# A change to a kernel

A Trainium2 kernel in raw Bass. Each change is traced through the code before it is run; then its result is given, and at the end why.

## The inputs

From the reference program:

~~~python
kernel_name = 'mk_gnn_resnorm_d4_gnn_r8_53d14e'
~~~

The reference program's inputs, by name, type and shape:

~~~text
x: float32 [12500, 64]
src: int32 [200000]
dst: int32 [200000]
edge_attr_32: float32 [200000, 32]
edge_type_32: int32 [200000]
L0_gnn_W1_l: float32 [64, 64]
L0_gnn_b1: float32 [64]
L0_gnn_W1_r: float32 [64, 64]
L0_gnn_W2_l: float32 [64, 64]
L0_gnn_b2: float32 [64]
L0_gnn_W2_r: float32 [64, 64]
L2_gnn_relation_emb: float32 [32, 64]
L2_gnn_W: float32 [128, 64]
L3_gnn_W1: float32 [96, 64]
L3_gnn_b1: float32 [64]
L3_gnn_W2: float32 [64, 64]
L3_gnn_b2: float32 [64]
~~~

## The kernel

This version passes the check below. Parts that the changes do not touch are left out, as marked.

~~~python
from contextlib import ExitStack
import concourse.bass as bass
from concourse import mybir
ALU = mybir.AluOpType
ACT = mybir.ActivationFunctionType
AX = mybir.AxisListType.X
F32 = mybir.dt.float32
I32 = mybir.dt.int32
BF16 = mybir.dt.bfloat16
P = 128
NODES = 12500
EDGES = 200000
D = 64
EA = 32
REL = 32
# ... lines 16 to 18 left out
G = 7
J = 1568
JG = J // G
T = (P * J + 99 * (P - 1)) // P
TG = T // G
# ... lines 24 to 30 left out
assert T == 1666 and T % (2 * G) == 0 and J % (2 * G) == 0
assert J < PACK and J * (PACK + 1) < 1 << 24 and PAIRS % UP == 0
class Chain:
    def __init__(self, eng, sem):
        self.eng, self.sem, self.n, self.loop = eng, sem, 0, 0
    def inc(self, ins):
        ins.then_inc(self.sem, 1)
        self.n += 1
        return self.n
    def wait_for(self, n):
        self.eng.wait_ge(self.sem, self.loop + n)
    def wait(self):
        self.eng.wait_ge(self.sem, self.loop + self.n)
    def link(self, ins):
        self.inc(ins)
# ... lines 46 to 52 left out
def build(nc, A, out):
    with ExitStack() as ctx:
        def sb(name, shape, dt=F32):
            return ctx.enter_context(nc.sbuf_tensor(name, shape, dt))
        def sem(name):
            return ctx.enter_context(nc.semaphore(name))
        def dram(name, shape, dt=F32):
            return nc.dram_tensor(name, shape, dt, kind="Internal").ap()
        NA = NB * D
        nodes12 = sb("nodes12", [P, 2 * NA])
# ... lines 63 to 69 stand in the diff
        ident = sb("ident", [P, P])
        ident16 = sb("ident16", [P, P], BF16)
# ... lines 72 to 77 stand in the diff
        counts2 = sb("counts2", [P, PAIRS])
        pair_no = sb("pair_no", [P, UP])
        S = [sb(f"S{h}", [P, G * P]) for h in range(2)]
        ST = [sb(f"ST{h}", [P, G * P]) for h in range(2)]
        M = [sb(f"M{h}", [P, G * 96]) for h in range(2)]
        GP = G * P
        ST16 = [ST[k // 2][:].bitcast(BF16)[:, (k % 2) * GP:(k % 2 + 1) * GP] for k in range(4)]
        def slots(array):
            s16 = [array[:, 2 * GP:4 * GP].bitcast(BF16)[:, k * GP:(k + 1) * GP] for k in range(4)]
            return [S[0][:], S[1][:], array[:, 0:GP], array[:, GP:2 * GP]], s16, array[:, 4 * GP:NA]
        M2 = [sb(f"M2{h}", [P, G * 65]) for h in range(2)]
        nidx = [sb(f"nidx{h}", [P, G], I32) for h in range(4)]
        ps = [ctx.enter_context(nc.psum_tensor(f"ps{i}", [P, 512], F32)) for i in range(8)]
        rec_d = dram("rec_d", [P * T, 2 + EA])
        rec_s = dram("rec_s", [P * T, 3])
# ... lines 93 to 110 left out
        def pool_wait(pool, s, v):
            pool.wait_ge(s, v)
            pool.sem_inc(s_nop, 1)
        with nc.Block() as block:
            @block.gpsimd
            def _(pool):
                nc.gpsimd.iota(iota_n[:], pattern=[[1, P]], base=0, channel_multiplier=0,
                               allow_small_or_imprecise_dtypes=True).then_inc(s_const, 1)
                nc.gpsimd.memset(ident[:], 0.0).then_inc(s_const, 1)
# ... lines 120 to 122 left out
                nc.gpsimd.affine_select(out=ident[:], in_=ident[:], compare_op=ALU.not_equal, fill=1.0,
# ... lines 124 to 136 left out
        def rank(o):
            W, PW, rec = width[o], pay_width[o], recs[o]
            near_in, far_in = (A["dst"], A["src"]) if o == "d" else (A["src"], A["dst"])
            nearI, farI, relI = view(0, 0).bitcast(I32), view(0, 1).bitcast(I32), view(0, 2).bitcast(I32)
            pair, mask, scan, pos = view(1, 0), view(1, 1), view(1, 2), view(1, 3)
            weight, first, odd = view(0, 0), view(0, 1), view(0, 2)
            packed, low, high, step_up = (S[1][:, 64 * k:64 * k + PAIRS] for k in range(4))
# ... lines 144 to 146 left out
            iota_t = cmp = nodes[2][:, 2 * J:2 * J + T]
# ... lines 148 to 165 left out
            def pool(pl):
                pl.wait_ge(s_v, v0 + 1)
                nc.gpsimd.iota(iota_t, pattern=[[1, T]], base=0, channel_multiplier=0,
                               allow_small_or_imprecise_dtypes=True).then_inc(s_pe, 1)
            def vector(dve):
# ... lines 171 to 185 left out
                c.inc(nc.vector.tensor_scalar(weight, odd, PACK - 1.0, 1.0, ALU.mult, ALU.add))
# ... lines 187 to 190 left out
                c.link(nc.vector.scalar_tensor_tensor(out=scan, in0=scan, scalar=float(NB), in1=mask,
                                                      op0=ALU.mult, op1=ALU.add))
# ... lines 193 to 195 left out
                c.link(nc.vector.tensor_copy(pair_no[:], iota_n[:, 0:UP]))
                with dve.Fori(0, PAIRS // UP, 1) as i:
                    c.enter(i, 5 * UP + 1)
                    for j in range(UP):
# ... lines 200 to 202 left out
                        c.link(nc.vector.tensor_tensor_scan(scan, ones[:, 0:1].to_broadcast([P, J]), mask, zero,
                                                            ALU.mult, ALU.add))
                        c.inc(nc.vector.tensor_scalar(counts2[:, bass.ds(i * UP + j, 1)], scan[:, J - 1:J], 0.0, None,
                                                      ALU.add))
                        c.link(nc.vector.scalar_tensor_tensor(out=mask, in0=pair, scalar=number, in1=scan,
                                                              op0=ALU.is_equal, op1=ALU.mult))
                        c.link(nc.vector.tensor_tensor(pos, pos, mask, ALU.add))
                    c.link(nc.vector.tensor_scalar(pair_no[:], pair_no[:], float(UP), None, ALU.add))
# ... lines 211 to 221 left out
                c.link(nc.vector.tensor_scalar(totI, ps[0][0:NB, 0:1], float(P - 1), None, ALU.add))
# ... lines 223 to 228 left out
                c.link(nc.vector.tensor_scalar(S[0][0:NB, 0:NB], ident[0:NB, 0:NB], small[0:NB, 4:5], float(P),
# ... lines 230 to 232 left out
                c.inc(nc.vector.tensor_scalar(base[:], ps[2][:, 0:NB], -1.0, None, ALU.add))
                for q in range(7):
                    row = tblk[o].rearrange("p (g w) -> p g w", w=8)[:, 34 * q:34 * q + 34, 0:G]
                    src = ps[3 + q // 2][0:1, (q % 2) * 256:(q % 2) * 256 + 238].rearrange("p (g w) -> p g w", w=G)
                    c.inc(nc.vector.tensor_scalar(row, src, -1.0, None, ALU.add))
# ... lines 238 to 244 left out
                c.inc(nc.vector.tensor_tensor(pos, scan, mask, ALU.add))
# ... lines 246 to 248 left out
                c.link(nc.vector.tensor_copy(pair_no[:], iota_n[:, 0:UP]))
                with dve.Fori(0, PAIRS // UP, 1) as i:
                    c.enter(i, 3 * UP + 1)
                    for j in range(UP):
                        q = bass.ds(i * UP + j, 1)
                        c.link(nc.vector.tensor_scalar(first, odd, step_up[:, q], low[:, q], ALU.mult, ALU.add))
                        c.link(nc.vector.scalar_tensor_tensor(out=mask, in0=pair, scalar=pair_no[:, j:j + 1], in1=first,
                                                              op0=ALU.is_equal, op1=ALU.mult))
                        c.link(nc.vector.tensor_tensor(pos, pos, mask, ALU.add))
                    c.link(nc.vector.tensor_scalar(pair_no[:], pair_no[:], float(UP), None, ALU.add))
# ... lines 259 to 264 left out
                c.link(nc.vector.scalar_tensor_tensor(out=scan, in0=mask, scalar=float(T), in1=scan,
                                                      op0=ALU.mult, op1=ALU.add))
                c.link(nc.vector.tensor_copy(posI, scan))
                vn[0] = c.n
            def tensor(pe):
# ... lines 270 to 276 left out
                nc.tensor.matmul(ps[2][:, 0:NB], ones[0:NB, :], S[0][0:NB, 0:NB], start=True, stop=False)
                nc.tensor.matmul(ps[2][:, 0:NB], before[:], cnt[:], start=False, stop=True)
                for q in range(7):
                    last = nc.tensor.matmul(ps[3 + q // 2][0:1, (q % 2) * 256:(q % 2) * 256 + 238],
                                            ones[0:NB, 0:1], cmp[0:NB, 238 * q:238 * q + 238],
                                            start=True, stop=True)
                last.then_inc(s_pe, 1)
# ... lines 284 to 287 left out
        def scatter(o):
# ... lines 289 to 296 left out
            def sync(sp):
                ea_v = A["ea"].rearrange("(p j) w -> p (j w)", p=P)
                def load(i, h, first):
                    if not first:
                        sp.wait_ge(s_st[h], st0 + i)
                    sp.dma_start(M[h][:, 0:G * EA], ea_v[:, bass.ds((2 * i + h) * (G * EA), G * EA)]
# ... lines 303 to 305 left out
                with sp.Fori(1, TR, 1) as i:
                    for h in range(2):
                        load(i, h, False)
            def scalar(act):
                def stage_group(i, h, first):
                    if not first:
                        act.wait_ge(s_scat[h], sc0 + i * (16 * G))
                    g = 2 * i + h
                    nc.scalar.copy(nidx[h][:], posI[:, bass.ds(g * G, G)]).then_inc(s_ac[h], 1)
                    nc.scalar.copy(stage[h][:, :, 0:PW], pay[:, bass.ds(g * G, G), :]).then_inc(s_ac[h], 1)
                    if o == "d":
                        act.wait_ge(s_ea[h], ea0 + 16 * i + 16)
                        nc.scalar.copy(stage[h][:, :, 2:W], eabuf[h]).then_inc(s_ac[h], 1)
                    act.wait_ge(s_ac[h], ac0 + NC * i + NC)
                    act.sem_inc(s_st[h], 1)
                for h in range(2):
                    stage_group(0, h, True)
                with act.Fori(1, TR, 1) as i:
                    for h in range(2):
                        stage_group(i, h, False)
            def pool(pl):
                with pl.Fori(0, TR, 1) as i:
# ... lines 328 to 339 left out
        def readback_d():
            W, CT = width["d"], 49
            trips = T // CT // 2
            buf = [nodes[1][:, h * CT * W:(h + 1) * CT * W] for h in range(2)]
            rv = rec_d.rearrange("(p t) w -> p (t w)", p=P)
            def sync(sp):
                def load(i, h, first):
                    if not first:
                        sp.wait_ge(s_cp[h], i * 2)
                    sp.dma_start(buf[h], rv[:, bass.ds((2 * i + h) * (CT * W), CT * W)]).then_inc(s_rd[h], 16)
                for h in range(2):
                    load(0, h, True)
                with sp.Fori(1, trips, 1) as i:
                    for h in range(2):
                        load(i, h, False)
            def vector(dve):
                with dve.Fori(0, trips, 1) as i:
                    for h in range(2):
                        dve.wait_ge(s_rd[h], 16 * i + 16)
                        col = bass.ds((2 * i + h) * CT, CT)
                        records = buf[h].rearrange("p (t w) -> p t w", w=W)
                        rows = buf[h].bitcast(I32).rearrange("p (t w) -> p t w", w=W)[:, :, 0]
                        nc.vector.tensor_copy(far["d"][:, col], rows).then_inc(s_cp[h], 1)
                        nc.vector.tensor_copy(loc["d"][:, col], records[:, :, 1]).then_inc(s_cp[h], 1)
            return sync, vector
# ... lines 365 to 373 stand in the diff
        rcnt = cnt
# ... lines 375 to 449 stand in the diff
                def _(dve):
                    c = Chain(dve, s_v)
                    c.n = vn[0]
                    f(c)
                    vn[0] = c.n
        def bc(v):
            return v[:, :].unsqueeze(2).to_broadcast([P, NB, D])
        s_sq = sem("s_sq")
        sq_n = [0]
        def root(v, r):
            with nc.Block() as block:
# ... lines 461 to 464 left out
                def _(dve):
# ... lines 466 to 471 left out
                    c.link(nc.vector.tensor_tensor(r[:], r[:], nv[2][:], ALU.add))
# ... lines 473 to 475 left out
        def layernorm(a, b, dst):
            def moments(c):
                c.link(nc.vector.tensor_reduce(nv[0][:], a, AX, ALU.add))
# ... lines 479 to 481 left out
                c.link(nc.vector.tensor_reduce(nv[0][:], b, AX, ALU.add))
                c.link(nc.vector.tensor_scalar(nv[0][:], nv[0][:], 1.0 / D, EPS_LN, ALU.mult, ALU.add))
            def scale(c):
                c.link(nc.vector.reciprocal(nv[1][:], nv[1][:]))
                c.link(nc.vector.tensor_tensor(dst, a, bc(nv[1]), ALU.mult))
# ... lines 487 to 489 left out
        def l2norm(a, b, dst):
            def squares(c):
                c.link(nc.vector.tensor_tensor(b, a, a, ALU.mult))
                c.link(nc.vector.tensor_reduce(nv[0][:], b, AX, ALU.add))
            def scale(c):
                c.link(nc.vector.tensor_scalar(nv[1][:], nv[1][:], EPS_L2, None, ALU.max))
                c.link(nc.vector.reciprocal(nv[1][:], nv[1][:]))
                c.link(nc.vector.tensor_tensor(dst, a, bc(nv[1]), ALU.mult))
# ... lines 498 to 500 left out
        def store_table(tab, parts):
            with nc.Block() as block:
                @block.sync
                def _(sp):
                    tv = tab.rearrange("(p b) w -> p b w", p=P)
                    for src, lo, hi in parts:
                        sp.dma_start(tv[:, :, lo:hi], src).then_inc(s_dma, 16)
                    sp.wait_ge(s_dma, dma_n[0] + 16 * len(parts))
            dma_n[0] += 16 * len(parts)
        s_ix = [sem(f"s_ix{h}") for h in range(2)]
        ga = [[sem(f"s_ga{n}_{h}") for h in range(2)] for n in range(5)]
# ... lines 512 to 518 stand in the diff
                skip_runtime_bounds_check_because="a tile's block is a count of buckets minus one")[1]
        def stage_indices(act, o, i, h, first):
            g = 2 * i + h
            if not first:
                act.wait_ge(s_grp, n_g[0] + 2 * i + h - 1)
            nc.scalar.copy(nidx[h][:], far[o][:, bass.ds(g * G, G)]).then_inc(s_ix[h], 1)
        def gather_rows(pool, s_ga, tab, i, h, stride, w):
            pool_wait(pool, s_ix[h], n_ix[0] + i + 1)
            for k in range(G):
                pool.indirect_dma_start(M[h][:, k * stride:k * stride + w], None, tab[:, :],
                                        bass.IndirectOffsetOnAxis(nidx[h][:, k:k + 1], 0)).then_inc(s_ga[h], 16)
        def onehot(dve, o, i, h, first):
            g = 2 * i + h
            if not first:
                dve.wait_ge(s_grp, n_g[0] + 2 * i + h - 1)
            near = loc[o][:, bass.ds(g * G, G)].unsqueeze(2).to_broadcast([P, G, P])
            nc.vector.tensor_tensor(S[h][:].rearrange("p (g n) -> p g n", g=G), iota_b, near,
                                    ALU.is_equal).then_inc(s_oh, 1)
        def add_tiles(dve, o, i, h, bank):
# ... lines 538 to 540 left out
            for k in range(G):
                a = acc[:, bass.ds(blk[k], 1), :]
                nc.vector.tensor_tensor(a, a, bank[:, k * 65:(k + 1) * 65].unsqueeze(1), ALU.add).then_inc(s_add, 1)
                dve.wait_ge(s_add, (n_acc[0] + g) * G + k + 1)
            dve.sem_inc(s_acc, 1)
        def seg_pass(o, tab, first_steps=None):
            s_ga = ga[n_pass[0]]
            with nc.Block() as block:
                @block.scalar
                def _(act):
                    for h in range(2):
                        stage_indices(act, o, 0, h, True)
                    with act.Fori(1, R, 1) as i:
# ... lines 554 to 556 left out
                def _(pool):
                    with pool.Fori(0, R, 1) as i:
                        for h in range(2):
                            gather_rows(pool, s_ga, tab, i, h, 65, D)
                    for h in range(2):
                        pool.wait_ge(s_ga[h], 16 * G * R)
                @block.vector
                def _(dve):
# ... lines 565 to 573 left out
                    with dve.Fori(1, R, 1) as i:
# ... lines 575 to 578 left out
                    add_tiles(dve, o, R - 1, 1, ps[1])
                @block.tensor
                def _(pe):
                    def group(i, h, first):
                        g = 2 * i + h
                        pe.wait_ge(s_oh, n_g[0] + g + 1)
                        if not first:
                            pe.wait_ge(s_acc, n_acc[0] + g - 1)
                        pe.wait_ge(s_ga[h], 16 * G * (i + 1))
                        for k in range(G):
                            last = nc.tensor.matmul(ps[h][:, k * 65:(k + 1) * 65], S[h][:, k * P:(k + 1) * P],
                                                    M[h][:, k * 65:(k + 1) * 65], start=True, stop=True)
                        last.then_inc(s_grp, 1)
                    for h in range(2):
                        group(0, h, True)
                    with pe.Fori(1, R, 1) as i:
                        for h in range(2):
                            group(i, h, False)
            n_ix[0] += R
# ... lines 598 to 641 left out
            block.gpsimd(scat_pool)
            block.vector(read_vector)
        dma_n[0] += loads + 16
        sorted_s = nodes[2][:, 0:T * 3]
        with nc.Block() as block:
            @block.sync
            def _(sp):
                sp.dma_start(sorted_s, rec_s.rearrange("(p t) w -> p (t w)", p=P)).then_inc(s_dma, 16)
            @block.vector
# ... lines 651 to 656 stand in the diff
                records = sorted_s.rearrange("p (t w) -> p t w", w=3)
                c.inc(nc.vector.tensor_copy(far["s"][:, :],
                                            sorted_s.bitcast(I32).rearrange("p (t w) -> p t w", w=3)[:, :, 0]))
                c.inc(nc.vector.tensor_copy(loc["s"][:, :], records[:, :, 1]))
                c.inc(nc.vector.tensor_copy(rel[:, :], records[:, :, 2]))
                c.wait()
                vn[0] = c.n
        dma_n[0] += 16
        seg_pass("d", table[0])
# ... lines 666 to 677 left out
        vector_steps(lambda c: c.link(nc.vector.tensor_tensor(Y, Y, X, ALU.add)))
# ... lines 679 to 683 left out
        for layer in range(3):
            store_table(table[layer % 2], [(Z, 0, D)])
            def l1_sum(c):
                if layer == 0:
                    c.inc(nc.vector.tensor_copy(Y, X))
                else:
                    c.inc(nc.vector.tensor_tensor(Y, Y, H, ALU.add))
                clear_acc(c)
            seg_pass("s", table[layer % 2], l1_sum)
            def l1_step(c):
                c.link(nc.vector.tensor_tensor(acc[:, :, 0:D], acc[:, :, 0:D], bc(dinv), ALU.mult))
                c.link(nc.vector.tensor_tensor(H, acc[:, :, 0:D], H, ALU.add))
            vector_steps(l1_step)
            l2norm(H, Z, H)
            if layer < 2:
                vector_steps(lambda c: c.link(nc.vector.tensor_tensor(Z, H, bc(dinv), ALU.mult)))
        def l1_end(c):
            c.link(nc.vector.tensor_tensor(Y, Y, H, ALU.add))
            c.link(nc.vector.scalar_tensor_tensor(out=Y, in0=Y, scalar=0.25, in1=X, op0=ALU.mult, op1=ALU.add))
        vector_steps(l1_end)
        layernorm(Y, H, X)
# ... lines 705 to 711 stand in the diff
        run = [sb(f"run{h}", [P, G + 1]) for h in range(2)]
        fac = [sb(f"fac{h}", [P, G]) for h in range(4)]
        fresh = far["d"][:].bitcast(F32)
        s_at = {n: sem("s_at_" + n) for n in ("st", "stc", "p", "mask", "v", "vt", "max", "me", "arg", "ex", "w", "agg",
                                              "fac", "own", "acc", "s32", "out")}
        n_at = [0, 0]
        SL = 4
        ga4 = [[sem(f"s_gb{n}_{h}") for h in range(SL)] for n in range(2)]
        s_ix4 = [sem(f"s_iy{h}") for h in range(SL)]
        def need(eng, s, v):
            if not isinstance(v, int) or v > 0:
                eng.wait_ge(s, v)
        def schedule(eng, step, extra, enter=None, leave=None):
            PEEL = SL + 2
            for t in range(PEEL):
                step(t, t % SL, t // SL)
            LOOPS = (TG - PEEL) // SL - 1
            with eng.Fori(0, LOOPS, 1) as i:
                if enter:
                    enter(i)
                for u in range(SL):
                    step(i * SL + (PEEL + u), (PEEL + u) % SL, i + (PEEL + u) // SL)
            if leave:
                leave(LOOPS)
            for t in range(PEEL + SL * LOOPS, TG + extra):
                step(t, t % SL, t // SL)
        def there(t, lo=0, hi=TG):
            return not isinstance(t, int) or lo <= t < hi
        def attention_pass(hop, tab, P3):
# ... lines 741 to 748 left out
            with nc.Block() as block:
                @block.gpsimd
                def _(pool):
                    def step(t, u, turn):
                        pool_wait(pool, s_ix4[u], ix0[u] + turn + 1)
                        for k in range(G):
                            pool.indirect_dma_start(M4[u][:, k * 96:(k + 1) * 96], None, tab[:, :],
                                                    bass.IndirectOffsetOnAxis(nidx[u][:, k:k + 1], 0)
                                                    ).then_inc(s_ga[u], 16)
                    schedule(pool, step, 0)
# ... lines 759 to 761 left out
                def _(act):
                    def stage(g, u):
                        need(act, q["w"], b0 + g - SL + 1 if not isinstance(g, int) or g >= SL else 0)
                        nc.scalar.copy(nidx[u][:], far["s"][:, bass.ds(g * G, G)]).then_inc(s_ix4[u], 1)
                    def step(t, u, turn):
                        w = (u + 1) % SL
                        v = (u + 2) % SL
                        x = (u + 3) % SL
                        if there(t + 1):
                            act.wait_ge(q["st"], b0 + t + 2)
                            nc.scalar.copy(ST16[w], turned).then_inc(q["stc"], 1)
                            act.wait_ge(s_oh, n_g[0] + t + 2)
                            if there(t - 1):
                                act.wait_ge(q["vt"], b0 + t)
                            nc.scalar.activation(V[w % 2], S16[w], ACT.Copy, bias=-BIG,
                                                 scale=BIG).then_inc(q["mask"], 1)
                        if there(t - 2):
                            act.wait_ge(q["max"], b0 + t - 1)
                            nc.scalar.activation(fac[v][:], fac[v][:], ACT.Exp).then_inc(q["fac"], 1)
                            act.wait_ge(q["arg"], b0 + t - 1)
                            if there(t - 4):
                                act.wait_ge(s_grp, n_g[0] + t - 3)
                            Wv = M2[v % 2][:, 0:G * 65].rearrange("p (g w) -> p g w", w=65)
                            nc.scalar.activation(Wv[:, :, D], sc[v][:], ACT.Exp).then_inc(q["ex"], 1)
                            act.wait_ge(q["ex"], b0 + t - 1)
                        if there(t - 5):
                            g = t - 5
                            blk = tile_blocks(mybir.EngineType.Activation, "s", g)
                            act.wait_ge(q["acc"], b0 + g + 1)
                        for k in range(G):
                            if there(t - 2):
                                ins = nc.scalar.activation(Wv[:, k, 0:D], M4[v][:, k * 96:k * 96 + D], ACT.Copy,
                                                           scale=Wv[:, k, D:D + 1])
                                if k == G - 1:
                                    ins.then_inc(q["w"], 1)
                            if there(t - 5):
                                need(act, q["out"], (b0 + g) * G + k)
                                nc.scalar.copy(acc[:, bass.ds(blk[k], 1), :],
                                               sums[x % 2][:, k + 1:k + 2, :]).then_inc(q["out"], 1)
                        if there(t + 1):
                            if there(t - 3):
                                act.wait_ge(s_grp, n_g[0] + t - 2)
                            nc.scalar.copy(S4[w], S16[w]).then_inc(q["s32"], 1)
                        if there(t - 2) and there(t + 2):
                            stage(t + 2, v)
                    def stage_first(act):
                        act.wait_ge(q["st"], b0 + 1)
                        nc.scalar.copy(ST16[0], turned).then_inc(q["stc"], 1)
                        act.wait_ge(s_oh, n_g[0] + 1)
                        nc.scalar.activation(V[0], S16[0], ACT.Copy, bias=-BIG, scale=BIG).then_inc(q["mask"], 1)
                        nc.scalar.copy(S4[0], S16[0]).then_inc(q["s32"], 1)
# ... lines 813 to 815 left out
                    schedule(act, step, 5)
                @block.tensor
                def _(pe):
                    def turn_onehots(g, u):
                        pe.wait_ge(s_oh, n_g[0] + g + 1)
                        need(pe, q["stc"], b0 + g)
                        for k in range(G):
                            last = nc.tensor.transpose(turned[:, k * P:(k + 1) * P],
                                                       S16[u][:, k * P:(k + 1) * P], ident16[:])
                        last.then_inc(q["st"], 1)
                    def near_part(g, u):
# ... lines 827 to 830 left out
                        for k in range(G):
                            for j in range(3):
                                last = nc.tensor.matmul(ps[4 + u % 2][:, k * REL:(k + 1) * REL],
                                                        ST16[u][:, k * P:(k + 1) * P],
                                                        P3[:, bass.ds(blk[k], 1), j * REL:(j + 1) * REL],
                                                        start=(j == 0), stop=(j == 2))
                        last.then_inc(q["p"], 1)
                    def step(t, u, turn):
                        v, w = (u + 3) % SL, (u + 1) % SL
                        if there(t + 1):
                            turn_onehots(t + 1, w)
                        if there(t - 3):
                            x = (u + 1) % SL
                            pe.wait_ge(q["w"], b0 + t - 2)
                            pe.wait_ge(q["s32"], b0 + t - 2)
                            if there(t - 5):
                                pe.wait_ge(q["acc"], b0 + t - 4)
                            for k in range(G):
                                last = nc.tensor.matmul(ps[6 + x % 2][:, k * 65:(k + 1) * 65],
                                                        S4[x][:, k * P:(k + 1) * P],
                                                        M2[x % 2][:, k * 65:(k + 1) * 65], start=True, stop=True)
                            last.then_inc(s_grp, 1)
                        if there(t + 1):
                            near_part(t + 1, w)
                        if there(t - 1):
                            pe.wait_ge(q["max"], b0 + t)
                            for k in range(G):
                                for j in range(3):
                                    last = nc.tensor.matmul(ps[4 + v % 2][:, 256 + k:257 + k],
                                                            ST16[v][:, k * P:(k + 1) * P],
                                                            run3[v % 2][:, j, k:k + 1], start=(j == 0), stop=(j == 2))
                            last.then_inc(q["me"], 1)
                        if there(t):
                            pe.wait_ge(q["v"], b0 + t + 1)
                            for k in range(G):
                                last = nc.tensor.transpose(ps[2 + k // 4][:, (k % 4) * P:(k % 4 + 1) * P],
                                                           V[u % 2][:, k * P:(k + 1) * P], ident[:])
                            last.then_inc(q["vt"], 1)
                    turn_onehots(0, 0)
                    near_part(0, 0)
                    schedule(pe, step, 3)
                @block.vector
                def _(dve):
                    c = Chain(dve, q["own"])
                    c.n = own0
                    def onehot4(g, u):
# ... lines 877 to 879 left out
                        near = loc["s"][:, bass.ds(g * G, G)].unsqueeze(2).to_broadcast([P, G, P])
                        nc.vector.tensor_tensor(S16[u].rearrange("p (g n) -> p g n", g=G), iota_b, near,
# ... lines 882 to 888 left out
                    def step(t, u, turn):
# ... lines 890 to 894 left out
                        def tile_sum(k):
                            if there(a):
                                c.wait_for(sum_at[0])
                                sum_at[0] = c.inc(nc.vector.scalar_tensor_tensor(
                                    out=R1[:, k + 1, :], in0=R1[:, k, :], scalar=fac[ua][:, k:k + 1],
                                    in1=ps[6 + ua % 2][:, k * 65:(k + 1) * 65], op0=ALU.mult, op1=ALU.add))
                        R0, R1 = sums[1 - ua % 2], sums[ua % 2]
# ... lines 902 to 905 left out
                        if there(m):
                            new, old = run[um % 2], run[1 - um % 2]
                            fr = fresh[:, bass.ds(m * G, G)]
# ... lines 909 to 917 left out
                            max_at = c.inc(nc.vector.tensor_tensor_scan(top, fr, mt[:], new[:, 0:1], ALU.add, ALU.max))
# ... lines 919 to 922 left out
                        if there(m):
                            c.wait_for(max_at)
                            c.inc(nc.vector.tensor_tensor(fac[um][:], new[:, 0:G], fr, ALU.add))
# ... lines 926 to 940 left out
                        if there(t):
# ... lines 942 to 945 left out
                            c.inc(nc.vector.tensor_tensor(tv, iota_n[:, 0:REL].unsqueeze(1).to_broadcast(one),
                                                          rel[:, bass.ds(t * G, G)].unsqueeze(2).to_broadcast(one),
                                                          ALU.is_equal))
                        tile_sum(4)
                        if there(t):
                            dve.wait_ge(s_ga[u], 16 * G * (turn + 1))
                            dve.wait_ge(q["p"], b0 + t + 1)
                            uv_at = c.inc(nc.vector.tensor_tensor(
                                uv, Mv[:, :, D:D + REL],
                                ps[4 + u % 2][:, 0:G * REL].rearrange("p (g r) -> p g r", r=REL), ALU.add))
# ... lines 956 to 960 left out
                        if there(t):
# ... lines 962 to 965 left out
                            c.inc(nc.vector.tensor_reduce(s1[:], uv, AX, ALU.add))
                        c.wait()
                        if there(a):
                            dve.sem_inc(q["acc"], 1)
                        if there(t):
# ... lines 971 to 974 left out
                            nc.vector.tensor_tensor(Vv, Vv, s1[:].unsqueeze(2).to_broadcast([P, G, P]),
                                                    ALU.add).then_inc(q["v"], 1)
# ... lines 977 to 981 left out
                    schedule(dve, step, 4, lambda i: c.enter(i, steps), lambda n: c.leave(n))
# ... lines 983 to 985 left out
        V2 = sb("V2", [P, G * REL])
# ... lines 987 to 1005 left out
        def l2_start(c):
            c.inc(nc.vector.tensor_copy(ident16[:], ident[:]))
            c.inc(nc.vector.tensor_copy(Y, X))
            c.inc(nc.vector.tensor_copy(H, X))
            row = nodes[4][0:1, 0:T]
            c.link(nc.vector.tensor_copy(row.rearrange("p (g w) -> p g w", w=G),
                                         tblk["s"].rearrange("p (g w) -> p g w", w=8)[:, :, 0:G]))
            c.link(nc.vector.tensor_tensor(nodes[4][0:1, T + 1:2 * T], row[:, 1:T], row[:, 0:T - 1], ALU.not_equal))
            c.link(nc.vector.memset(nodes[4][0:1, T:T + 1], 1.0))
        vector_steps(l2_start)
        with nc.Block() as block:
            CH = 476
            @block.tensor
            def _(pe):
                for n, k in enumerate(range(0, T, CH)):
                    w = min(CH, T - k)
                    nc.tensor.matmul(ps[n][:, 0:w], ones[0:1, :], nodes[4][0:1, T + k:T + k + w], start=True,
                                     stop=True).then_inc(s_pe, 1)
            @block.vector
            def _(dve):
                for n, k in enumerate(range(0, T, CH)):
                    w = min(CH, T - k)
# ... lines 1028 to 1030 left out
        for hop in range(2):
# ... lines 1032 to 1034 left out
            def hop_start(c):
# ... lines 1036 to 1040 left out
                c.inc(nc.vector.memset(sums[1], 0.0))
# ... lines 1042 to 1044 left out
            def hop_sum(c):
# ... lines 1046 to 1048 left out
                c.link(nc.vector.tensor_tensor(Y, Y, Z, ALU.add))
            vector_steps(hop_sum)
            l2norm(Y, Z, Y)
            vector_steps(lambda c: c.link(nc.vector.scalar_tensor_tensor(out=H, in0=H, scalar=0.5, in1=Y, op0=ALU.mult,
                                                                         op1=ALU.add)))
# ... lines 1054 to 1059 left out
        vector_steps(lambda c: c.link(nc.vector.tensor_tensor(Y, X, H, ALU.add)))
# ... lines 1061 to 1063 left out
        hT = [V0[0:D + 1, :], work[0:D + 1, 0:GP]]
        w_ea = sb("w_ea", [KE, D])
        w_ea3 = [sb(f"w_ea3_{j}", [KE, D], BF16) for j in range(3)]
# ... lines 1067 to 1069 left out
        def edge_mlp_pass(U3):
# ... lines 1071 to 1080 left out
            UW = 3 * D // 2
# ... lines 1082 to 1088 left out
            with nc.Block() as block:
                @block.sync
                def _(sp):
                    def step(t, u, turn):
                        if there(t - SL):
                            sp.wait_ge(q["split"], t - SL + 1)
                        sp.dma_start(eb[u], rv[:, bass.ds(t * EW, EW)]).then_inc(s_eb[u], 16)
                    for t in range(4):
                        step(t, t, 0)
                    with sp.Fori(1, TG // SL, 1) as i:
                        for u in range(SL):
                            step(i * SL + u, u, i)
                    for t in range(TG // SL * SL, TG):
                        step(t, t % SL, t // SL)
                @block.vector
                def _(dve):
                    c = Chain(dve, q["own"])
                    def one_hots(g, u):
# ... lines 1107 to 1109 left out
                        near = loc["d"][:, bass.ds(g * G, G)].unsqueeze(2).to_broadcast([P, G, P])
                        nc.vector.tensor_tensor(S16[u].rearrange("p (g n) -> p g n", g=G), iota_b, near,
                                                ALU.is_equal).then_inc(s_oh, 1)
                    def split(g, u, turn):
                        dve.wait_ge(s_eb[u], 16 * (turn + 1))
# ... lines 1115 to 1123 left out
                    def accumulate(g, u):
                        blk = tile_blocks(mybir.EngineType.DVE, "d", g)
                        dve.wait_ge(s_grp, g0 + g + 1)
                        for k in range(G):
                            a = acc[:, bass.ds(blk[k], 1), :]
                            c.link(nc.vector.tensor_tensor(a, a, ps[6 + u % 2][:, k * 65:(k + 1) * 65].unsqueeze(1),
                                                           ALU.add))
                        dve.sem_inc(s_acc, 1)
                    def step(t, u, turn):
                        w = (u + 1) % SL
                        if there(t + 1):
                            one_hots(t + 1, w)
                            split(t + 1, w, turn + (u + 1) // SL)
                        if there(t - 3):
                            accumulate(t - 3, w)
# ... lines 1139 to 1143 left out
                def _(act):
                    def copies(g, u):
                        blk = tile_blocks(mybir.EngineType.Activation, "d", g)
                        if there(g - 2):
                            act.wait_ge(q["h"], g - 1)
                            act.sem_inc(q["run"], 1)
                        for k in range(G):
                            ins = nc.scalar.copy(uc[u % 2][:, k * UW:(k + 1) * UW].unsqueeze(1),
                                                 U3w[:, bass.ds(blk[k], 1), :])
                        ins.then_inc(q["uc"], 1)
                        act.wait_ge(q["st"], g + 1)
                        nc.scalar.copy(ST16[u], turned).then_inc(q["et"], 1)
                        nc.scalar.copy(eT[u % 2], e_turned).then_inc(q["et"], 1)
                        if there(g - SL):
                            act.wait_ge(s_grp, g0 + g - SL + 1)
                        nc.scalar.copy(S4[u], S16[u]).then_inc(q["s32"], 1)
                    def step(t, u, turn):
                        w, v = (u + 1) % SL, (u + 3) % SL
                        if there(t + 1):
                            copies(t + 1, w)
                        if there(t):
                            act.wait_ge(q["h"], t + 1)
                            if there(t - 2):
                                act.wait_ge(q["m"], t - 1)
                            nc.scalar.activation(hT[u % 2][0:D, 0:512], ps[2][0:D, 0:512],
                                                 ACT.Relu).then_inc(q["hc"], 1)
                            nc.scalar.activation(hT[u % 2][0:D, 512:GP], ps[3][0:D, 0:GP - 512],
                                                 ACT.Relu).then_inc(q["hc"], 1)
                        if there(t - 1):
                            act.wait_ge(q["m"], t)
                            if there(t - 3):
                                act.wait_ge(s_grp, g0 + t - 2)
                            nc.scalar.activation(M2[v % 2][:, 0:G * 65].rearrange("p (g w) -> p g w", w=65)[:, :, 0:D],
                                                 ps[4][:, 0:G * D].rearrange("p (g w) -> p g w", w=D),
                                                 ACT.Relu).then_inc(q["mc"], 1)
# ... lines 1179 to 1181 left out
                def _(pe):
                    def turn_over(g, u):
# ... lines 1184 to 1189 left out
                        for k in range(G):
                            last = nc.tensor.transpose(e_turned[:, k * P:(k + 1) * P], e16[u % 2][:, k, :], ident16[:])
                        last.then_inc(q["st"], 1)
                    def step(t, u, turn):
                        w, v, x = (u + 1) % SL, (u + 3) % SL, (u + 2) % SL
                        if there(t + 1):
                            turn_over(t + 1, w)
                        if there(t):
                            pe.wait_ge(q["et"], 2 * (t + 1))
                            pe.wait_ge(q["uc"], t + 1)
                            if there(t - 1):
                                pe.wait_ge(q["hc"], 2 * t)
                            for k in range(G):
                                o_ap = ps[2 + k // 4][0:D, (k % 4) * P:(k % 4 + 1) * P]
                                for j in range(3):
                                    nc.tensor.matmul(o_ap, uc16[u % 2][:, k, j * D:(j + 1) * D],
                                                     ST16[u][:, k * P:(k + 1) * P], start=(j == 0), stop=False)
                                for j in range(3):
                                    last = nc.tensor.matmul(o_ap, w_ea3[j][:], eT[u % 2][:, k * P:(k + 1) * P],
                                                            start=False, stop=(j == 2))
                            last.then_inc(q["h"], 1)
                        if there(t - 1):
                            pe.wait_ge(q["hc"], 2 * t)
                            if there(t - 2):
                                pe.wait_ge(q["mc"], t - 1)
                            for k in range(G):
                                last = nc.tensor.matmul(ps[4][:, k * D:(k + 1) * D], hT[v % 2][:, k * P:(k + 1) * P],
                                                        wts["w3c"][:], start=True, stop=True)
                            last.then_inc(q["m"], 1)
                        if there(t - 2):
                            pe.wait_ge(q["mc"], t - 1)
                            pe.wait_ge(q["s32"], t - 1)
                            if there(t - 4):
                                pe.wait_ge(s_acc, n_acc[0] + t - 3)
                            for k in range(G):
                                last = nc.tensor.matmul(ps[6 + x % 2][:, k * 65:(k + 1) * 65],
                                                        S4[x][:, k * P:(k + 1) * P],
                                                        M2[x % 2][:, k * 65:(k + 1) * 65], start=True, stop=True)
                            last.then_inc(s_grp, 1)
# ... lines 1229 to 1299 left out
~~~

## The check

Each version is built for the chip and then run in the instruction-level simulator with its race detector on. The run must end, and the outputs must be finite and agree with the reference within bounds. A version can fail by a data race, a semaphore race, a deadlock, NaN or inf, wrong values, a read of memory that it has not written, or a refusal by the build. The simulator fills memory that was never written with NaN and refuses most reads of bytes that still belong to an earlier tile.

## Change 1, to the kernel above

~~~diff
--- before.py
+++ after.py
@@ -63,7 +63,7 @@
         nodes = [sb("nodes0", [P, NA]), nodes12[:, 0:NA], nodes12[:, NA:2 * NA], sb("nodes3", [P, NB * (D + 1)]),
                  sb("nodes4", [P, NA])]
         far = {o: sb(f"far_{o}", [P, T], I32) for o in "ds"}
-        loc = {o: sb(f"loc_{o}", [P, T]) for o in "ds"}
+        loc = {o: sb(f"loc_{o}", [P, T], BF16) for o in "ds"}
         rel = sb("rel", [P, T])
         tblk_sb = sb("tblk", [33, TG * 8], I32)
         tblk = {"d": tblk_sb[0:1, :], "s": tblk_sb[32:33, :]}
@@ -72,6 +72,7 @@
         before = sb("before", [P, P])
         ones = sb("ones", [P, P])
         iota_n = sb("iota_n", [P, P])
+        iota16 = sb("iota16", [P, P], BF16)
         small = sb("small", [P, 8])
         cnt = sb("cnt", [P, NB])
         base = sb("base", [P, NB])
@@ -365,9 +366,8 @@
         acc = nodes[3][:, 0:NB * (D + 1)].rearrange("p (b w) -> p b w", w=D + 1)
         X, H, Y, Z = (nodes[i][:, 0:NA].rearrange("p (b w) -> p b w", w=D) for i in (0, 1, 2, 4))
         work = sb("work", [P, 2 * 8 * (D + 1)])
-        ct_words, ctT_words = work[:, 0:8 * (D + 1)], work[:, 8 * (D + 1):]
-        ct = ct_words[:, 0:4 * P].rearrange("p (b w) -> p b w", w=P)
-        ctT = ctT_words[:, 0:4 * P]
+        ct = [S[h][:, 0:4 * P].rearrange("p (b w) -> p b w", w=P) for h in range(2)]
+        ctT = [ST[h][:, 0:4 * P] for h in range(2)]
         wts = {n: sb(f"w_{n}", list(A[n].shape)) for n in ("w0a", "w0b", "w3a", "w3c", "WT", "relT")}
         bias = {n: sb(f"b_{n}", [P, D]) for n in ("b0a", "b0b", "b3a")}
         pq_w = sb("pq_w", [D, 2 * REL])
@@ -375,75 +375,86 @@
         nv = [sb(f"nv{i}", [P, NB]) for i in range(3)]
         dinv = sb("dinv", [P, NB])
         s_lc, s_lt, s_la, s_lm, s_lo = (sem(n) for n in ("s_lc", "s_lt", "s_la", "s_lm", "s_lo"))
-        lin_n = [0]
+        lin_n, lin_c = [0], [0]
         def node_linear(inA, scale, inB, w, bias_ap, relu, dst):
             K = P if inB is not None else D
-            base_n = lin_n[0]
+            halves = 1 if inB is None else 2
+            n0, c0 = lin_n[0], lin_c[0]
             R = NB // 4
+            def exists(i):
+                return not isinstance(i, int) or 0 <= i < R
+            def pieces(eng, step):
+                for i in range(2):
+                    step(i, i)
+                with eng.Fori(1, R // 2 - 1, 1) as r:
+                    for h in range(2):
+                        step(2 * r + h, h)
+                for i in range(R - 3, R):
+                    step(i, i % 2)
             with nc.Block() as block:
                 @block.vector
                 def _(dve):
-                    def gather_cat(i, first):
-                        if not first:
-                            dve.wait_ge(s_lt, base_n + i)
+                    def inputs(i, h):
+                        if exists(i - 2):
+                            dve.wait_ge(s_lt, n0 + i - 1)
                         b4 = bass.ds(i * 4, 4)
                         if scale is None:
-                            a = nc.vector.tensor_copy(ct[:, :, 0:D], inA[:, b4, 0:D])
+                            a = nc.vector.tensor_copy(ct[h][:, :, 0:D], inA[:, b4, 0:D])
                         else:
-                            a = nc.vector.tensor_tensor(ct[:, :, 0:D], inA[:, b4, 0:D],
+                            a = nc.vector.tensor_tensor(ct[h][:, :, 0:D], inA[:, b4, 0:D],
                                                         scale[:, b4].unsqueeze(2).to_broadcast([P, 4, D]), ALU.mult)
                         a.then_inc(s_lc, 1)
                         if inB is not None:
-                            nc.vector.tensor_copy(ct[:, :, D:P], inB[:, b4, 0:D]).then_inc(s_lc, 1)
-                        else:
-                            dve.sem_inc(s_lc, 1)
-                    gather_cat(0, True)
-                    def finish(i):
-                        dve.wait_ge(s_lm, base_n + i + 1)
+                            nc.vector.tensor_copy(ct[h][:, :, D:P], inB[:, b4, 0:D]).then_inc(s_lc, 1)
+                    def step(i, h):
+                        if exists(i + 2):
+                            inputs(i + 2, h)
+                        dve.wait_ge(s_lm, n0 + i + 1)
                         b4 = bass.ds(i * 4, 4)
-                        src = ps[2][:, 0:4 * D].rearrange("p (b w) -> p b w", w=D)
+                        src = ps[2 + h][:, 0:4 * D].rearrange("p (b w) -> p b w", w=D)
                         if bias_ap is not None:
-                            ins = nc.vector.tensor_tensor(dst[:, b4, :], src, bias_ap.unsqueeze(1).to_broadcast([P, 4, D]), ALU.add)
+                            ins = nc.vector.tensor_tensor(dst[:, b4, :], src,
+                                                          bias_ap.unsqueeze(1).to_broadcast([P, 4, D]), ALU.add)
                         else:
                             ins = nc.vector.tensor_copy(dst[:, b4, :], src)
                         ins.then_inc(s_lo, 1)
-                    with dve.Fori(1, R, 1) as i:
-                        gather_cat(i, False)
-                        finish(i - 1)
-                    finish(R - 1)
+                    inputs(0, 0)
+                    inputs(1, 1)
+                    pieces(dve, step)
                     if relu:
-                        dve.wait_ge(s_lo, base_n + R)
+                        dve.wait_ge(s_lo, n0 + R)
                         nc.vector.tensor_scalar(dst[:, :, :], dst[:, :, :], 0.0, None, ALU.max)
                 @block.tensor
                 def _(pe):
-                    def blocks(i, first):
-                        pe.wait_ge(s_lc, 2 * base_n + 2 * i + 2)
-                        if not first:
-                            pe.wait_ge(s_la, base_n + i)
+                    def turn(i, h):
+                        pe.wait_ge(s_lc, c0 + halves * (i + 1))
+                        if exists(i - 2):
+                            pe.wait_ge(s_la, n0 + i - 1)
                         for k in range(4):
-                            last = nc.tensor.transpose(ps[0][:, k * P:(k + 1) * P], ct[:, k, :], ident[:])
+                            last = nc.tensor.transpose(ps[h][:, k * P:(k + 1) * P], ct[h][:, k, :], ident[:])
                         last.then_inc(s_lt, 1)
-                        pe.wait_ge(s_la, base_n + i + 1)
-                        if not first:
-                            pe.wait_ge(s_lo, base_n + i)
+                    def step(i, h):
+                        if exists(i + 1):
+                            turn(i + 1, 1 - h)
+                        pe.wait_ge(s_la, n0 + i + 1)
+                        if exists(i - 2):
+                            pe.wait_ge(s_lo, n0 + i - 1)
                         for k in range(4):
-                            last = nc.tensor.matmul(ps[2][:, k * D:(k + 1) * D], ctT[0:K, k * P:(k + 1) * P], w,
-                                                    start=True, stop=True)
+                            last = nc.tensor.matmul(ps[2 + h][:, k * D:(k + 1) * D], ctT[h][0:K, k * P:(k + 1) * P],
+                                                    w, start=True, stop=True)
                         last.then_inc(s_lm, 1)
-                    blocks(0, True)
-                    with pe.Fori(1, R, 1) as i:
-                        blocks(i, False)
+                    turn(0, 0)
+                    pieces(pe, step)
                 @block.scalar
                 def _(act):
-                    def copy(i, first):
-                        act.wait_ge(s_lt, base_n + i + 1)
-                        if not first:
-                            act.wait_ge(s_lm, base_n + i)
-                        nc.scalar.copy(ctT[0:K, :], ps[0][0:K, :]).then_inc(s_la, 1)
-                    copy(0, True)
-                    with act.Fori(1, R, 1) as i:
-                        copy(i, False)
+                    def step(i, h):
+                        act.wait_ge(s_lt, n0 + i + 1)
+                        if exists(i - 2):
+                            act.wait_ge(s_lm, n0 + i - 1)
+                        nc.scalar.copy(ctT[h][0:K, :], ps[h][0:K, :]).then_inc(s_la, 1)
+                    pieces(act, step)
             lin_n[0] += R
+            lin_c[0] += halves * R
         def vector_steps(f):
             with nc.Block() as block:
                 @block.vector
@@ -512,7 +523,7 @@
         s_oh, s_grp, s_acc, s_add = sem("s_oh"), sem("s_grp"), sem("s_acc"), sem("s_add")
         n_ix, n_pass, n_g, n_acc = [0], [0], [0], [0]
         R = TG // 2
-        iota_b = iota_n[:, :].unsqueeze(1).to_broadcast([P, G, P])
+        iota_b = iota16[:, :].unsqueeze(1).to_broadcast([P, G, P])
         def tile_blocks(engine, o, g):
             return nc.values_load_multi_w_load_instructions(
                 tblk[o][:, bass.ds(g * 8, G)], engines=[engine], min_val=0, max_val=NB - 1,
@@ -651,6 +662,7 @@
             def _(dve):
                 c = Chain(dve, s_v)
                 c.n = vn[0]
+                c.inc(nc.vector.tensor_copy(iota16[:], iota_n[:]))
                 clear_acc(c)
                 ones_column(c)
                 dve.wait_ge(s_dma, dma_n[0] + 16)
@@ -705,7 +717,7 @@
         V0 = sb("V0", [P, GP])
         run3 = [sb(f"run3_{h}", [P, 3, G], BF16) for h in range(2)]
         rest = sb("rest", [P, G])
-        sums = [w.rearrange("p (g w) -> p g w", w=D + 1) for w in (ct_words, ctT_words)]
+        sums = [work[:, h * 8 * (D + 1):(h + 1) * 8 * (D + 1)].rearrange("p (g w) -> p g w", w=D + 1) for h in range(2)]
         ty = sb("ty", [P, G * REL])
         sc = [sb(f"sc{h}", [P, G]) for h in range(4)]
         mt = sb("mt", [P, G])
~~~

### Trace

1. Hunks in order.
 - `loc` becomes BF16 `[P, T]`.
 - `iota16`, a `[P, P]` BF16 tile, is added.
 - `ct` and `ctT` leave `work` and become two-entry lists over `S[h][:, 0:512]` and `ST[h][:, 0:512]`.
 - `node_linear` gets a two-deep pipeline over PSUM `ps[0]`/`ps[1]` (transposes) and `ps[2]`/`ps[3]` (products). It uses s_lc, s_lt, s_la, s_lm, s_lo and a new base `lin_c`.
 - `iota_b` broadcasts `iota16`.
 - One copy fills `iota16` in the sorted_s block.
 - `sums` slices `work` directly.

2. Is BF16 exact for `loc`? The one-hot compares `near` with columns 0..127, all of which BF16 holds exactly. A padding value lies outside 0..127 or is meant to match; its value is in left-out lines. A value outside that range, rounded to 8 significant bits, cannot land on a smaller integer inside it unless it is fractional or close to 127.5. Writers are `tensor_copy(loc["d"][:, col], records[:, :, 1])` and its "s" twin. These are VectorE copies from fp32 that cast, so the slots hold real BF16 numbers. Every printed reader goes through `bass.ds(g * G, G)` and `to_broadcast`, with no bitcast. The compare `tensor_tensor(S[h]..., iota_b, near, ALU.is_equal)` takes two BF16 SBUF inputs into fp32. The Trainium skill's VectorE page says compute is fp32 internally, so the result is exactly 0 or 1. In the `S16` form the output is BF16 and still exact.

3. Who writes `iota16` before its first read? `c.inc(nc.vector.tensor_copy(iota16[:], iota_n[:]))` does, in the sorted_s block, whose vector body ends in `c.wait()`. The first printed `iota_b` reader is `onehot` in `seg_pass("d", table[0])`, a later block. `iota_n` comes from the gpsimd iota in the opening block and has already been read by `rank`. The added instruction bumps `c.n` through `inc`, and `vn[0] = c.n` carries that forward, so later absolute waits shift with it. Its neighbour `clear_acc` writes other bytes.

4. Trip coverage. NB is on a left-out line, but `99 * (P - 1)` in T equals (NB-1)(P-1) for NB = 100, which also fits 12500 nodes. So `R` = 25. `pieces` runs 0 and 1, then `Fori(1, 11)` with r = 1..10 giving i = 2..21, then `range(22, 25)` with h = 0, 1, 0. Every piece runs once, and parity is always i % 2. In the loop `exists` returns True for a symbolic i; i+2 is at most 23 and i-2 at least 0, so both are right. At i = 22 `inputs(24, 0)` runs; at 23 and 24 it is skipped. PE's `turn(i + 1, 1 - h)` reaches 24 at i = 23 and stops.

5. Is `ct[h]` overwritten while PE still reads it? `inputs(i)` waits `s_lt >= n0 + i - 1`, so transposes 0..i-2 are complete. For i = 2 that is value 1, the first turn. For i = 24 it is 23, turns 0..22. The reader of the same buffer is turn i-2, so it is covered. In the other direction `turn` waits `c0 + halves * (i + 1)`. With two inputs, i = 0 needs 2 and i = 24 needs 50, and `lin_c` grows by 50. With one input the old sequencer `sem_inc` is gone and the count is i+1, growing by 25. All increments come from VectorE instructions on one strict FIFO queue, so a later piece's copy cannot stand in for an earlier one.

6. PSUM banks for transposes. `turn(i)` writes `ps[h]` after `s_la >= n0 + i - 1`, which means ScalarE copies 0..i-2 are done. Copy i-1 may be running, but it reads `ps[1-h]`, another bank. The Trainium skill's PSUM page says collisions are per bank and quadrant, so this overlap is clean. ScalarE reads `ps[h]` only after `s_lt >= n0 + i + 1`, and turn i+2 into that bank needs `s_la >= n0 + i + 1`.

7. `ctT[h]` and the product bank. Copy i writes `ctT[h]` after `s_lm >= n0 + i - 1`, so product i-2 has finished reading. PE reads it after `s_la >= n0 + i + 1`. Product i writes `ps[2 + h]` after `s_lo >= n0 + i - 1`, so the VectorE evacuation of i-2 is complete. VectorE reads after `s_lm >= n0 + i + 1`. The next product, i+1, goes to the other bank. i = 2 gives 1, 3, 1, 3; i = 24 gives 23, 25, 23, 25. Each holds.

8. Deadlock? VectorE: inputs 0 and 1, then step 0 wants s_lt 1. PE turn 0 wants only s_lc, so that is met. PE step 0 does turn 1, then wants s_la 1, which ScalarE gives after turn 0; product 0 follows and VectorE finishes 0. In general VectorE step i needs turn i+1, which sits at the front of PE step i and needs inputs i+1 from VectorE step i-1 plus copy i-1. PE step i needs finish i-2. No edge points forward. In the tail, i = 24 waits only on copy 24 and finish 22.

9. Could `dst` alias `inA` or `inB`? Piece i is read by `inputs(i)` before product i exists, and `inputs(i + 2)` touches other blocks than finish i. An equal layout in place is therefore safe. The relu waits `s_lo >= n0 + R` before it rereads `dst`, so the same-engine read-after-write is fenced.

10. Do `S` and `ST` have live data when `node_linear` runs? Printed uses are rank scratch, one-hots and turned one-hots, each refilled inside its own block. 512 of 896 columns fit. `ST` also backs `ST16`, rewritten by `copy(ST16[0], turned)` at each pass start. The call sites of `node_linear` are left out, so data parked there cannot be excluded fully, but nothing printed does it.

11. With `inB` None, `ct[h][:, :, D:P]` is stale. A transpose takes `in.T @ identity` over partitions, so stale columns 64..127 only reach output rows 64..127, and `ps[h][0:K, :]` copies rows 0..63. After `seg_pass` those columns hold fp32 one-hots written over all 896 columns, hence finite. A call made before any seg_pass would be the exception; the printed order gives no such call.

12. `sums` spans 0:520 and 520:1040 of `work`, the same bytes as before. `hT[1]` still takes `work[0:65, 0:896]`. Whether some left-out line still names `ct_words` cannot be seen. Space shrinks: 6664 bytes saved against 256 added.

13. Weighing: no fault follows from the printed lines. The riskiest new access is the transpose into `ps[h]` while ScalarE drains the other bank, closed by `pe.wait_ge(s_la, n0 + i - 1)`. What remains is unseen users of `loc`, `S` or the old names. The forecast is a pass.

Verdict before the run: it passes the check (chance of passing: 87 in 100).

### Result

The version passed the check.

## Why change 1 passed

A near version failed with a semaphore race:

~~~text
SemaphoreRace: PE (I-5488) waits for semaphore $118 s_lc >= 102, which can be met by DVE (I-5397) (incremented it to 101), DVE (I-5398) (incremented it to 102) and also by DVE (I-5398) (incremented it to 102), DVE (I-5400) (incremented it to 104): on hardware the wait may pass after either.
~~~

From that version to this one:

~~~diff
--- before.py
+++ after.py
@@ -64,5 +64,5 @@
                  sb("nodes4", [P, NA])]
         far = {o: sb(f"far_{o}", [P, T], I32) for o in "ds"}
-        loc = {o: sb(f"loc_{o}", [P, T]) for o in "ds"}
+        loc = {o: sb(f"loc_{o}", [P, T], BF16) for o in "ds"}
         rel = sb("rel", [P, T])
         tblk_sb = sb("tblk", [33, TG * 8], I32)
@@ -73,4 +73,5 @@
         ones = sb("ones", [P, P])
         iota_n = sb("iota_n", [P, P])
+        iota16 = sb("iota16", [P, P], BF16)
         small = sb("small", [P, 8])
         cnt = sb("cnt", [P, NB])
@@ -375,8 +376,9 @@
         dinv = sb("dinv", [P, NB])
         s_lc, s_lt, s_la, s_lm, s_lo = (sem(n) for n in ("s_lc", "s_lt", "s_la", "s_lm", "s_lo"))
-        lin_n = [0]
+        lin_n, lin_c = [0], [0]
         def node_linear(inA, scale, inB, w, bias_ap, relu, dst):
             K = P if inB is not None else D
-            n0 = lin_n[0]
+            halves = 1 if inB is None else 2
+            n0, c0 = lin_n[0], lin_c[0]
             R = NB // 4
             def exists(i):
@@ -405,6 +407,4 @@
                         if inB is not None:
                             nc.vector.tensor_copy(ct[h][:, :, D:P], inB[:, b4, 0:D]).then_inc(s_lc, 1)
-                        else:
-                            dve.sem_inc(s_lc, 1)
                     def step(i, h):
                         if exists(i + 2):
@@ -428,5 +428,5 @@
                 def _(pe):
                     def turn(i, h):
-                        pe.wait_ge(s_lc, 2 * n0 + 2 * i + 2)
+                        pe.wait_ge(s_lc, c0 + halves * (i + 1))
                         if exists(i - 2):
                             pe.wait_ge(s_la, n0 + i - 1)
@@ -455,4 +455,5 @@
                     pieces(act, step)
             lin_n[0] += R
+            lin_c[0] += halves * R
         def vector_steps(f):
             with nc.Block() as block:
@@ -523,5 +524,5 @@
         n_ix, n_pass, n_g, n_acc = [0], [0], [0], [0]
         R = TG // 2
-        iota_b = iota_n[:, :].unsqueeze(1).to_broadcast([P, G, P])
+        iota_b = iota16[:, :].unsqueeze(1).to_broadcast([P, G, P])
         def tile_blocks(engine, o, g):
             return nc.values_load_multi_w_load_instructions(
@@ -662,4 +663,5 @@
                 c = Chain(dve, s_v)
                 c.n = vn[0]
+                c.inc(nc.vector.tensor_copy(iota16[:], iota_n[:]))
                 clear_acc(c)
                 ones_column(c)
~~~

The easiest break is PE reading `ct[h]` before its inputs land, because two pieces of `s_lc` increments are now outstanding at once. In this version every increment rides on a VectorE copy or multiply. PE waits `pe.wait_ge(s_lc, c0 + halves * (i + 1))`, with `halves` equal to 1 when `inB is None` and `lin_c[0] += halves * R` carrying the base.

The near version filled the missing half with `dve.sem_inc(s_lc, 1)` and waited for `2 * n0 + 2 * i + 2`. Its message names `s_lc >= 102`. With R = 25 that fits n0 = 50, i = 0: the third call, with one input. `inputs(0, 0)` and `inputs(1, 1)` are issued with no wait between them, so two engine increments and two sequencer increments can mix. In code order the four increments reach 101 (data), 102 (`sem_inc`), 103 (data) and 104 (`sem_inc`), so I-5397 is piece 0's data instruction and I-5398 and I-5400 are the two `sem_inc`s: the message's second set meets the wait with no data increment in it.

The rule behind the message: an increment that a wait does not count, and that could stand in for one that it counts, must be ordered after the wait or after the increments that the wait counts. The Trainium skill's PSUM page adds that a sequencer instruction waits only for dispatch of earlier work, so on a chip both `sem_inc`s could stand in for the data (not run). The original kernel used the same `sem_inc` safely: `dve.wait_ge(s_lt, base_n + i)` held piece i until PE had consumed piece i-1.

The trace in hindsight. Step 5 decided it: it recounted `c0 + halves * (i + 1)` as 2 to 50 for two inputs and 1 to 25 for one, noted that the sequencer `sem_inc` is gone, and used VectorE's FIFO queue. Steps 6 to 8 recount correctly with R = 25, and step 12's 6664 and 256 bytes hold. Steps 2, 10, 11 and 12 leaned on left-out lines: the padding value, the call sites and any remaining user of `ct_words`. The run settles these doubts for the check only. R = 25, inferred in step 4, also fits the 102 in the message.

To carry over. When a pipeline goes from one piece in flight to two, check whether one semaphore mixes increments attached to engine instructions with standalone `sem_inc`s; a handshake that held back the next piece may have been all that kept the counts unambiguous.
